# First full version of the gated cross-attention plus mixture-of-experts block, written with hand-placed semaphores over five engine queues and three SBUF phases

A Trainium2 kernel in raw Bass, reviewed for correctness before it was run.

## The reference

~~~python
import numpy as np
import jax
import jax.numpy as jnp
def _softmax(x, axis=-1):
    return jax.nn.softmax(x, axis=axis)
def _gelu(x):
    return jax.nn.gelu(x, approximate=True)
def _silu(x):
    return jax.nn.silu(x)
def _sigmoid(x):
    return jax.nn.sigmoid(x)
def _layernorm(x, axis=-1, eps=1e-05):
    m = jnp.mean(x, axis=axis, keepdims=True)
    v = jnp.var(x, axis=axis, keepdims=True)
    return (x - m) / jnp.sqrt(v + eps)
def _scatter_add(tgt, idx, src, axis=0):
    return tgt.at[idx].add(src)
def _segment_sum(src, seg, n):
    return jax.ops.segment_sum(src, seg, n)
kernel_name = 'mk_flamingo_gated_d1_seqx_r4_957b65'
def setup_inputs(seed: int=0):
    np.random.seed(seed)
    _w = jnp.asarray
    def _rec_inputs():
        import jax
        import jax.numpy as jnp
        _rk = jax.random.key(seed)
        x = -0.000125 + 0.9999 * jax.random.normal(jax.random.fold_in(_rk, 1), (4, 512, 512), jnp.float32)
        _lenS = 512 - jax.random.randint(jax.random.fold_in(_rk, 7), (4,), 0, max(1, 512 // 4) + 1, jnp.int32)
        _lenS2 = 1601 - jax.random.randint(jax.random.fold_in(_rk, 8), (4,), 0, max(1, 1601 // 4) + 1, jnp.int32)
        _ctx_2048P = jax.random.normal(jax.random.fold_in(_rk, 11), (4, 16, 512), jnp.float32)
        _ctx_2048c = jax.random.dirichlet(jax.random.fold_in(_rk, 511), 0.3 * jnp.ones((16,), jnp.float32), (4, 1601))
        _ctx_2048t = jnp.einsum('bsk,bkd->bsd', _ctx_2048c, _ctx_2048P)
        _ctx_2048t = _ctx_2048t * jax.lax.rsqrt(jnp.mean(jnp.square(_ctx_2048t)) + 1e-12) * 0.953939
        ctx_2048 = 1.72703e-05 + 1.00003 * (_ctx_2048t + 0.3 * jax.random.normal(jax.random.fold_in(_rk, 611), (4, 1601, 512), jnp.float32))
        _g = jax.random.normal(jax.random.fold_in(_rk, 9001), (2, 1), jnp.float32)
        _g = jnp.sign(_g) * jnp.maximum(jnp.abs(_g), 1.0) + (_g == 0) * 1.0
        g_xattn = _g[0]
        g_ffn = _g[1]
        return (x, ctx_2048, g_xattn, g_ffn)
    x, ctx_2048, g_xattn, g_ffn = _rec_inputs()
    def _L0_xattn_setup():
        import jax, jax.numpy as jnp
        import numpy as np
        DIM = 512
        NH = 16
        HD = DIM // NH
        EPS = 1e-06
        IMG_LEN = 257
        def rms_norm(x, w, eps=EPS):
            xf = x.astype(jnp.float32)
            y = xf * jax.lax.rsqrt(jnp.mean(xf * xf, axis=-1, keepdims=True) + eps)
            return y.astype(x.dtype) * w
        def linear(x, w, b):
            return jnp.einsum('blc,oc->blo', x, w) + b
        def attention(q, k, v):
            scale = 1.0 / jnp.sqrt(jnp.asarray(HD, q.dtype))
            scores = jnp.einsum('bqhd,bkhd->bhqk', q, k) * scale
            probs = jax.nn.softmax(scores, axis=-1)
            return jnp.einsum('bhqk,bkhd->bqhd', probs, v)
        key = jax.random.key(seed)
        ks = jax.random.split(key, 12)
        B, L = (2, 2048)
        s = 0.02
        inp = {'x': jax.random.normal(ks[0], (B, L, DIM), jnp.float32), 'context': jax.random.normal(ks[1], (B, 769, DIM), jnp.float32), 'q_w': jax.random.normal(ks[2], (DIM, DIM), jnp.float32) * s, 'q_b': jnp.zeros((DIM,), jnp.float32), 'k_w': jax.random.normal(ks[3], (DIM, DIM), jnp.float32) * s, 'k_b': jnp.zeros((DIM,), jnp.float32), 'v_w': jax.random.normal(ks[4], (DIM, DIM), jnp.float32) * s, 'v_b': jnp.zeros((DIM,), jnp.float32), 'k_img_w': jax.random.normal(ks[5], (DIM, DIM), jnp.float32) * s, 'k_img_b': jnp.zeros((DIM,), jnp.float32), 'v_img_w': jax.random.normal(ks[6], (DIM, DIM), jnp.float32) * s, 'v_img_b': jnp.zeros((DIM,), jnp.float32), 'o_w': jax.random.normal(ks[7], (DIM, DIM), jnp.float32) * s, 'o_b': jnp.zeros((DIM,), jnp.float32), 'norm_q_w': jnp.ones((DIM,), jnp.float32), 'norm_k_w': jnp.ones((DIM,), jnp.float32), 'norm_k_img_w': jnp.ones((DIM,), jnp.float32)}
        return inp
    _L0_xattn_all = _L0_xattn_setup()
    _L0_xattn_in = {k: v for k, v in _L0_xattn_all.items() if k in ('q_w', 'q_b', 'k_w', 'k_b', 'v_w', 'v_b', 'k_img_w', 'k_img_b', 'v_img_w', 'v_img_b', 'o_w', 'o_b', 'norm_q_w', 'norm_k_w', 'norm_k_img_w')}
    del _L0_xattn_all
    def _L0_ffn_setup():
        import jax, jax.numpy as jnp
        import numpy as np
        H = 512
        E = 8
        TOPK = 2
        I_MOE = 256
        I_SH = 1024
        def _silu_and_mul(gu):
            g, u = jnp.split(gu, 2, axis=-1)
            return jax.nn.silu(g) * u
        key = jax.random.key(seed)
        ks = jax.random.split(key, 6)
        s = lambda *sh: 1.0 / np.sqrt(sh[-2])
        hidden_states = jax.random.normal(ks[0], (2, 256, H), dtype=jnp.float32)
        w_gate = jax.random.normal(ks[1], (H, E), dtype=jnp.float32) * (1.0 / np.sqrt(H))
        w_gate_up = jax.random.normal(ks[2], (E, H, 2 * I_MOE), dtype=jnp.float32) * (1.0 / np.sqrt(H))
        w_down = jax.random.normal(ks[3], (E, I_MOE, H), dtype=jnp.float32) * (1.0 / np.sqrt(I_MOE))
        w_sh_gate_up = jax.random.normal(ks[4], (H, 2 * I_SH), dtype=jnp.float32) * (1.0 / np.sqrt(H))
        w_sh_down = jax.random.normal(ks[5], (I_SH, H), dtype=jnp.float32) * (1.0 / np.sqrt(I_SH))
        return {'hidden_states': hidden_states, 'w_gate': w_gate, 'w_gate_up': w_gate_up, 'w_down': w_down, 'w_sh_gate_up': w_sh_gate_up, 'w_sh_down': w_sh_down}
    _L0_ffn_all = _L0_ffn_setup()
    _L0_ffn_in = {k: v for k, v in _L0_ffn_all.items() if k in ('w_gate', 'w_gate_up', 'w_down', 'w_sh_gate_up', 'w_sh_down')}
    del _L0_ffn_all
    return {'x': x, 'ctx_2048': ctx_2048, 'g_xattn': g_xattn, 'g_ffn': g_ffn, 'L0_xattn_q_w': _L0_xattn_in['q_w'], 'L0_xattn_q_b': _L0_xattn_in['q_b'], 'L0_xattn_k_w': _L0_xattn_in['k_w'], 'L0_xattn_k_b': _L0_xattn_in['k_b'], 'L0_xattn_v_w': _L0_xattn_in['v_w'], 'L0_xattn_v_b': _L0_xattn_in['v_b'], 'L0_xattn_k_img_w': _L0_xattn_in['k_img_w'], 'L0_xattn_k_img_b': _L0_xattn_in['k_img_b'], 'L0_xattn_v_img_w': _L0_xattn_in['v_img_w'], 'L0_xattn_v_img_b': _L0_xattn_in['v_img_b'], 'L0_xattn_o_w': _L0_xattn_in['o_w'], 'L0_xattn_o_b': _L0_xattn_in['o_b'], 'L0_xattn_norm_q_w': _L0_xattn_in['norm_q_w'], 'L0_xattn_norm_k_w': _L0_xattn_in['norm_k_w'], 'L0_xattn_norm_k_img_w': _L0_xattn_in['norm_k_img_w'], 'L0_ffn_w_gate': _L0_ffn_in['w_gate'], 'L0_ffn_w_gate_up': _L0_ffn_in['w_gate_up'], 'L0_ffn_w_down': _L0_ffn_in['w_down'], 'L0_ffn_w_sh_gate_up': _L0_ffn_in['w_sh_gate_up'], 'L0_ffn_w_sh_down': _L0_ffn_in['w_sh_down']}
def reference(x, ctx_2048, g_xattn, g_ffn, L0_xattn_q_w, L0_xattn_q_b, L0_xattn_k_w, L0_xattn_k_b, L0_xattn_v_w, L0_xattn_v_b, L0_xattn_k_img_w, L0_xattn_k_img_b, L0_xattn_v_img_w, L0_xattn_v_img_b, L0_xattn_o_w, L0_xattn_o_b, L0_xattn_norm_q_w, L0_xattn_norm_k_w, L0_xattn_norm_k_img_w, L0_ffn_w_gate, L0_ffn_w_gate_up, L0_ffn_w_down, L0_ffn_w_sh_gate_up, L0_ffn_w_sh_down):
    import jax
    import jax.numpy as jnp
    def _L0_xattn_ref(x, context, q_w, q_b, k_w, k_b, v_w, v_b, k_img_w, k_img_b, v_img_w, v_img_b, o_w, o_b, norm_q_w, norm_k_w, norm_k_img_w):
        import jax, jax.numpy as jnp
        import numpy as np
        DIM = 512
        NH = 16
        HD = DIM // NH
        EPS = 1e-06
        IMG_LEN = 257
        def rms_norm(x, w, eps=EPS):
            xf = x.astype(jnp.float32)
            y = xf * jax.lax.rsqrt(jnp.mean(xf * xf, axis=-1, keepdims=True) + eps)
            return y.astype(x.dtype) * w
        def linear(x, w, b):
            return jnp.einsum('blc,oc->blo', x, w) + b
        def attention(q, k, v):
            scale = 1.0 / jnp.sqrt(jnp.asarray(HD, q.dtype))
            scores = jnp.einsum('bqhd,bkhd->bhqk', q, k) * scale
            probs = jax.nn.softmax(scores, axis=-1)
            return jnp.einsum('bhqk,bkhd->bqhd', probs, v)
        B, L, _ = x.shape
        ctx_img = context[:, :IMG_LEN]
        ctx_txt = context[:, IMG_LEN:]
        q = rms_norm(linear(x, q_w, q_b), norm_q_w).reshape(B, L, NH, HD)
        k = rms_norm(linear(ctx_txt, k_w, k_b), norm_k_w).reshape(B, -1, NH, HD)
        v = linear(ctx_txt, v_w, v_b).reshape(B, -1, NH, HD)
        k_img = rms_norm(linear(ctx_img, k_img_w, k_img_b), norm_k_img_w).reshape(B, -1, NH, HD)
        v_img = linear(ctx_img, v_img_w, v_img_b).reshape(B, -1, NH, HD)
        img_x = attention(q, k_img, v_img)
        txt_x = attention(q, k, v)
        out = (txt_x + img_x).reshape(B, L, DIM)
        return linear(out, o_w, o_b)
    def _L0_ffn_ref(hidden_states, w_gate, w_gate_up, w_down, w_sh_gate_up, w_sh_down):
        import jax, jax.numpy as jnp
        import numpy as np
        H = 512
        E = 8
        TOPK = 2
        I_MOE = 256
        I_SH = 1024
        def _silu_and_mul(gu):
            g, u = jnp.split(gu, 2, axis=-1)
            return jax.nn.silu(g) * u
        orig_shape = hidden_states.shape
        x = hidden_states.reshape(-1, orig_shape[-1])
        router_logits = x @ w_gate
        probs = jax.nn.softmax(router_logits, axis=-1)
        topk_w, topk_ids = jax.lax.top_k(probs, TOPK)
        topk_w = topk_w / jnp.sum(topk_w, axis=-1, keepdims=True)
        combine = jnp.sum(topk_w[..., None] * jax.nn.one_hot(topk_ids, E, dtype=x.dtype), axis=1)
        gu = jnp.einsum('th,ehf->etf', x, w_gate_up)
        act = _silu_and_mul(gu)
        eo = jnp.einsum('eti,eih->eth', act, w_down)
        routed = jnp.einsum('te,eth->th', combine, eo)
        shared = _silu_and_mul(x @ w_sh_gate_up) @ w_sh_down
        return (routed + shared).reshape(orig_shape)
    x = x + jnp.tanh(g_xattn[0]) * _L0_xattn_ref(_layernorm(x, axis=-1), ctx_2048, L0_xattn_q_w, L0_xattn_q_b, L0_xattn_k_w, L0_xattn_k_b, L0_xattn_v_w, L0_xattn_v_b, L0_xattn_k_img_w, L0_xattn_k_img_b, L0_xattn_v_img_w, L0_xattn_v_img_b, L0_xattn_o_w, L0_xattn_o_b, L0_xattn_norm_q_w, L0_xattn_norm_k_w, L0_xattn_norm_k_img_w)
    x = x + jnp.tanh(g_ffn[0]) * _L0_ffn_ref(_layernorm(x, axis=-1), L0_ffn_w_gate, L0_ffn_w_gate_up, L0_ffn_w_down, L0_ffn_w_sh_gate_up, L0_ffn_w_sh_down)
    return x
_drawn_inputs = setup_inputs
def setup_inputs(seed=0):
    import zlib
    import numpy as np
    out = dict(_drawn_inputs(seed))
    spreads = {'L0_xattn_q_b': (0.0, 0.365),
     'L0_xattn_k_b': (0.0, 0.8),
     'L0_xattn_v_b': (0.0, 0.1),
     'L0_xattn_k_img_b': (0.0, 0.8),
     'L0_xattn_v_img_b': (0.0, 0.1),
     'L0_xattn_o_b': (0.0, 0.1),
     'L0_xattn_norm_q_w': (1.0, 0.6),
     'L0_xattn_norm_k_w': (1.0, 0.6),
     'L0_xattn_norm_k_img_w': (1.0, 0.6)}
    factors = {}
    for name, (base, spread) in spreads.items():
        noise = np.random.default_rng([zlib.crc32(name.encode()), seed]).standard_normal(out[name].shape)
        drawn = base * np.exp(spread * noise) if base else spread * noise
        out[name] = jnp.asarray(drawn.astype(out[name].dtype))
    for name, factor in factors.items():
        out[name] = (out[name] * factor).astype(out[name].dtype)
    return out
~~~

## The kernel

A first version; none has passed the check yet.

The kernel computes the whole block in three phases separated by full barriers: projections and norms into DRAM scratch, attention per group of four heads, then the expert layer with the residual held in `acc`. Near-fp32 products come from splitting each operand into a rounded float32r high part and a remainder, and summing three matmuls. Row maxima enter the score matmul as four extra contraction rows, so one Exp per tile gives stable softmax weights for both the text and the image keys. Python queues record every instruction with handles, and each handle becomes a semaphore wait when the queue is flushed.

~~~python
import types
import numpy as np
from contextlib import ExitStack
import concourse.bass as bass
from concourse import mybir
F32 = mybir.dt.float32
F32R = mybir.dt.float32r
U32 = mybir.dt.uint32
ACT = mybir.ActivationFunctionType
ALU = mybir.AluOpType
AX = mybir.AxisListType
NB = 4
D = 512
LQ = 512
NTXT, NIMG = 1344, 257
NK = NTXT + NIMG
NKP = NK + 1
NKT = 13
SCALE = 1.0 / float(np.sqrt(np.float32(32.0)))
NE = 8
def bound(fn):
    if fn is None or not fn.__closure__:
        return fn
    cells = tuple(types.CellType(c.cell_contents) for c in fn.__closure__)
    return types.FunctionType(fn.__code__, fn.__globals__, fn.__name__, fn.__defaults__, cells)
class Queue:
    def __init__(self, sem):
        self.sem, self.n, self.ops = sem, 0, []
    def wait(self, *handles):
        self.ops.append((None, [h for h in handles if h is not None], None, 0))
    def do(self, fn, *waits, mark=True):
        self.ops.append((bound(fn), [h for h in waits if h is not None], self.sem if mark else None, 1))
        if mark:
            self.n += 1
            return (self.sem, self.n)
        return None
    def dma(self, slot, fn, *waits):
        self.ops.append((bound(fn), [h for h in waits if h is not None], slot.sem, 16))
        slot.n += 16
        return (slot.sem, slot.n)
    def flush(self, eng):
        seen = {}
        for fn, waits, sem, by in self.ops:
            for s, v in waits:
                if seen.get(id(s), 0) < v:
                    eng.wait_ge(s, v)
                    seen[id(s)] = v
            if fn is not None:
                ins = fn(eng)
                if sem is not None:
                    ins.then_inc(sem, by)
class Slot:
    def __init__(self, sem):
        self.sem, self.n = sem, 0
class Banks:
    def __init__(self, banks):
        self.banks, self.at, self.readers = banks, 0, [[] for _ in banks]
    def take(self):
        i = self.at % len(self.banks)
        self.at += 1
        r, self.readers[i] = self.readers[i], []
        return self.banks[i], i, r
    def read_by(self, i, handle):
        self.readers[i].append(handle)
def flamingo_program(nc, ap):
    ctx = ExitStack()
    with ctx:
        def sem(name):
            return ctx.enter_context(nc.semaphore(name))
        PE, DVE, ACTQ, POOL, SP = (Queue(sem(n)) for n in ("c_pe", "c_dve", "c_act", "c_pool", "c_sp"))
        slots = []
        def slot(name):
            slots.append(Slot(sem(name)))
            return slots[-1]
        def sb(stack, name, shape, dt):
            return stack.enter_context(nc.sbuf_tensor(name, shape, dt))
        ps = ctx.enter_context(nc.psum_tensor("ps", [128, 8, 512], F32))
        KHd = nc.dram_tensor("KHd", (NB, D, NKP), F32).ap()
        KLd = nc.dram_tensor("KLd", (NB, D, NKP), F32).ap()
        Vd = nc.dram_tensor("Vd", (NB, NK, D), F32).ap()
        QHd = nc.dram_tensor("QHd", (NB, D, LQ), F32).ap()
        QLd = nc.dram_tensor("QLd", (NB, D, LQ), F32).ap()
        def barrier():
            h = [(q.sem, q.n) for q in (PE, DVE, ACTQ, POOL) if q.n] + [(s.sem, s.n) for s in slots if s.n]
            for q in (PE, DVE, ACTQ, POOL, SP):
                q.wait(*h)
        def three(out, ah, al, bh, bl, first, last, *waits):
            PE.do(lambda e: e.matmul(out, ah, bh, start=first, stop=False), *waits, mark=False)
            PE.do(lambda e: e.matmul(out, ah, bl, start=False, stop=False), mark=False)
            return PE.do(lambda e: e.matmul(out, al, bh, start=False, stop=last), mark=last)
        ident = sb(ctx, "ident", [128, 128], F32)
        acc = sb(ctx, "acc", [128, 16, D], F32)
        tg = sb(ctx, "tg", [128, 2], F32)
        gin = sb(ctx, "gin", [128, 2], F32)
        s_c = slot("s_c")
        h_id = SP.dma(s_c, lambda e: e.dma_start(ident[:], ap["ident"]))
        SP.dma(s_c, lambda e: e.dma_start(gin[:, 0:1], ap["g_xattn"].partition_broadcast(128)))
        h_g = SP.dma(s_c, lambda e: e.dma_start(gin[:, 1:2], ap["g_ffn"].partition_broadcast(128)))
        h_tg = ACTQ.do(lambda e: e.activation(tg[:], gin[:], ACT.Tanh), h_g)
        p1 = ExitStack()
        bias = sb(p1, "bias", [128, 8, D], F32)
        QB, QNW, KB, KNW, VB, KIB, KINW, VIB = range(8)
        Wh = sb(p1, "Wh", [128, 5, 4, D], F32R)
        Wl = sb(p1, "Wl", [128, 5, 4, D], F32R)
        wraw = sb(p1, "wraw", [128, 4, D], F32)
        raw = sb(p1, "raw", [128, 2, 4, 256], F32)
        ch = sb(p1, "ch", [128, 2, 4, 256], F32R)
        cl = sb(p1, "cl", [128, 2, 4, 256], F32R)
        kf = sb(p1, "kf", [128, 3, D], F32)
        vf = sb(p1, "vf", [128, 3, D], F32)
        junk = sb(p1, "junk", [128, D], F32)
        sth = sb(p1, "sth", [128, 2, 4, 258], F32R)
        stl = sb(p1, "stl", [128, 2, 4, 258], F32R)
        xn = sb(p1, "xn", [128, 2, D], F32)
        st = sb(p1, "st", [128, 8, 8], F32)
        bst = sb(p1, "bst", [128, 2, 6], F32)
        mv = sb(p1, "mv", [128, 2, 2], F32)
        s_b, s_x, s_w = slot("s_b"), slot("s_x"), slot("s_w")
        s_raw = [slot(f"s_raw{i}") for i in range(2)]
        s_st = [slot(f"s_st{i}") for i in range(2)]
        s_v = [slot(f"s_v{i}") for i in range(3)]
        names = ["q_b", "norm_q_w", "k_b", "norm_k_w", "v_b", "k_img_b", "norm_k_img_w", "v_img_b"]
        for i, n in enumerate(names):
            h_bias = SP.dma(s_b, lambda e, i=i, n=n: e.dma_start(bias[:, i, :], ap[n].partition_broadcast(128)))
        xv = ap["x"].rearrange("b (t p) d -> p (b t) d", p=128)
        WQ, WK, WV, WKI, WVI = range(5)
        wsplit, wfree = {}, None
        def load_w(w, name):
            nonlocal wfree
            h = SP.dma(s_w, lambda e: e.dma_start(wraw[:], ap[name].rearrange("(k p) o -> p k o", p=128)), wfree)
            hh = ACTQ.do(lambda e: e.activation(Wh[:, w], wraw[:], ACT.Copy), h)
            hl = DVE.do(lambda e: e.tensor_sub(Wl[:, w], wraw[:], Wh[:, w].bitcast(F32)), h, hh)
            wfree = hl
            wsplit[w] = (hh, hl)
        load_w(WQ, "q_wT")
        h_x = []
        for b in range(NB):
            h_x.append(SP.dma(s_x, lambda e, b=b: e.dma_start(acc[:, 4 * b:4 * b + 4, :], xv[:, 4 * b:4 * b + 4, :])))
        h_x = [h_x[-1]] * NB
        for w, n in ((WK, "k_wT"), (WV, "v_wT"), (WKI, "k_img_wT"), (WVI, "v_img_wT")):
            load_w(w, n)
        mm, tr = Banks(range(0, 6)), Banks(range(6, 8))
        nst = 0
        st_last = [None] * 8
        def rms(src, rows, row_wait, nw):
            nonlocal nst
            r = nst % 8
            nst += 1
            a = ACTQ.do(lambda e: e.activation(junk[:rows], src, ACT.Square, accum_out=st[:rows, r, 0:1]),
                        row_wait, st_last[r], (ACTQ.sem, ACTQ.n) if ACTQ.n else None)
            b_ = DVE.do(lambda e: e.tensor_scalar(st[:rows, r, 1:2], st[:rows, r, 0:1], 1.0 / D, 1e-6, ALU.mult, ALU.add), a)
            c = ACTQ.do(lambda e: e.activation(st[:rows, r, 2:3], st[:rows, r, 1:2], ACT.Sqrt), b_)
            d = DVE.do(lambda e: e.reciprocal(st[:rows, r, 3:4], st[:rows, r, 2:3]), c)
            h = DVE.do(lambda e: e.scalar_tensor_tensor(src, src, st[:rows, r, 3:4], bias[:rows, nw, :], ALU.mult, ALU.mult), d)
            st_last[r] = h
            return h
        kf_free, vf_free = [None] * 3, [None] * 3
        st_free = [[] for _ in range(2)]
        nkf = nvf = 0
        def transposed(src, rows, src_wait, hi, lo, dst_waits, extra=False):
            bank, i, free = tr.take()
            for g in range(4):
                h = PE.do(lambda e, g=g: e.transpose(ps[:, bank, g * 128:g * 128 + rows], src[:, g * 128:g * 128 + 128], ident[:rows, :rows]),
                          src_wait, h_id, *free, mark=(g == 3))
            v = ps[:, bank, :].rearrange("p (g s) -> p g s", g=4)[:, :, 0:rows]
            a = ACTQ.do(lambda e: e.activation(hi, v, ACT.Copy), h, *dst_waits)
            d = DVE.do(lambda e: e.tensor_sub(lo, v, hi.bitcast(F32)), a, *dst_waits)
            tr.read_by(i, a)
            tr.read_by(i, d)
            return a, d, h
        xn_free = [None] * 2
        ch_free = [None] * 2
        q_pending = []
        q_done = []
        def finish_q(b, t, slot3, hnorm):
            s, c0 = (t // 2) % 2, 128 * (t % 2)
            a, d, ht = transposed(kf[:, slot3, :], 128, hnorm, sth[:, s, :, c0:c0 + 128], stl[:, s, :, c0:c0 + 128], st_free[s])
            kf_free[slot3] = ht
            q_done.extend([a, d])
            if t % 2:
                st_free[s] = []
                for src, dst in ((sth, QHd), (stl, QLd)):
                    st_free[s].append(POOL.dma(s_st[s], lambda e, src=src, dst=dst: e.dma_start(
                        dst[b].rearrange("(k p) s -> p k s", p=128)[:, :, 256 * s:256 * s + 256], src[:, s, :, 0:256].bitcast(F32)), *q_done))
                q_done.clear()
        for b in range(NB):
            for t in range(4):
                k = 4 * b + t
                xs = k % 2
                a = DVE.do(lambda e, k=k, xs=xs: e.bn_stats(bst[:, xs, :], acc[:, k, :]), h_x[b])
                a = DVE.do(lambda e, xs=xs: e.bn_aggr(mv[:, xs, :], bst[:, xs, :]), a)
                r = nst % 8
                nst += 1
                a = DVE.do(lambda e, xs=xs, r=r: e.tensor_scalar(st[:, r, 1:2], mv[:, xs, 1:2], 1e-5, None, ALU.add), a, st_last[r])
                c = ACTQ.do(lambda e, r=r: e.activation(st[:, r, 2:3], st[:, r, 1:2], ACT.Sqrt), a)
                d = DVE.do(lambda e, r=r: e.reciprocal(st[:, r, 3:4], st[:, r, 2:3]), c)
                d = DVE.do(lambda e, k=k, xs=xs, r=r: e.tensor_scalar(xn[:, xs, :], acc[:, k, :], mv[:, xs, 0:1], st[:, r, 3:4], ALU.subtract, ALU.mult), d, xn_free[xs])
                st_last[r] = d
                xh, xl = ch[:, xs, :, 0:128], cl[:, xs, :, 0:128]
                a, d, ht = transposed(xn[:, xs, :], 128, d, xh, xl, [ch_free[xs]])
                xn_free[xs] = ht
                if q_pending:
                    finish_q(*q_pending.pop())
                bank, i, free = mm.take()
                for kk in range(4):
                    hq = three(ps[:, bank, :], xh[:, kk], xl[:, kk], Wh[:, WQ, kk, :], Wl[:, WQ, kk, :], kk == 0, kk == 3, a, d, *wsplit[WQ], *free)
                ch_free[xs] = hq
                s3 = nkf % 3
                nkf += 1
                h = DVE.do(lambda e, s3=s3, bank=bank: e.tensor_tensor(kf[:, s3, :], ps[:, bank, :], bias[:, QB, :], ALU.add), hq, h_bias, kf_free[s3])
                mm.read_by(i, h)
                h = rms(kf[:, s3, :], 128, h, QNW)
                q_pending.append((b, t, s3, h))
        finish_q(*q_pending.pop())
        raw_free = [[] for _ in range(2)]
        ctf = ap["ctxT"]
        k_pending = []
        nchunk = 0
        def finish_k(b, c, j, rows, s, s3, hnorm, last, width):
            c0 = 128 * j
            a, d, ht = transposed(kf[:rows, s3, :], rows, hnorm, sth[:, s, :, c0:c0 + rows], stl[:, s, :, c0:c0 + rows], st_free[s])
            kf_free[s3] = ht
            k_done.extend([a, d])
            if c == 6:
                for q, dst in ((ACTQ, sth), (DVE, stl)):
                    if q is ACTQ:
                        k_done.append(q.do(lambda e, dst=dst: e.activation(dst[:, s, :, rows:rows + 1], dst[:, s, :, rows - 1:rows].bitcast(F32), ACT.Copy), a))
                    else:
                        k_done.append(q.do(lambda e, dst=dst: e.tensor_copy(dst[:, s, :, rows:rows + 1], dst[:, s, :, rows - 1:rows].bitcast(F32)), d))
            if last:
                st_free[s] = []
                for src, dst in ((sth, KHd), (stl, KLd)):
                    st_free[s].append(POOL.dma(s_st[s], lambda e, src=src, dst=dst: e.dma_start(
                        dst[b].rearrange("(k p) s -> p k s", p=128)[:, :, 256 * c:256 * c + width],
                        src[:, s, :, 0:width].bitcast(F32)), *k_done))
                k_done.clear()
        k_done = []
        for b in range(NB):
            for c in range(7):
                n = 256 if c < 6 else 65
                s = nchunk % 2
                nchunk += 1
                h = SP.dma(s_raw[s], lambda e, b=b, c=c, n=n, s=s: e.dma_start(
                    raw[:, s, :, 0:n], ctf[b].rearrange("(k p) s -> p k s", p=128)[:, :, 256 * c:256 * c + n]), *raw_free[s])
                hh = ACTQ.do(lambda e, n=n, s=s: e.activation(ch[:, s, :, 0:n], raw[:, s, :, 0:n], ACT.Copy), h, ch_free[s])
                hl = POOL.do(lambda e, n=n, s=s: e.tensor_tensor(cl[:, s, :, 0:n], raw[:, s, :, 0:n], ch[:, s, :, 0:n].bitcast(F32), ALU.subtract), h, hh, ch_free[s])
                raw_free[s] = [hh, hl]
                for j in range(2 if c < 6 else 1):
                    rows = 128 if c < 6 else 65
                    t = 2 * c + j
                    if t < 10:
                        parts = [(0, 128, WK, WV, KB, KNW, VB)]
                    elif t == 10:
                        parts = [(0, 64, WK, WV, KB, KNW, VB), (64, 128, WKI, WVI, KIB, KINW, VIB)]
                    else:
                        parts = [(0, rows, WKI, WVI, KIB, KINW, VIB)]
                    s3 = nkf % 3
                    nkf += 1
                    hk = []
                    for p0, p1_, wk, wv, kb, knw, vb in parts:
                        bank, i, free = mm.take()
                        for kk in range(4):
                            hm = three(ps[:rows, bank, :], ch[:, s, kk, 128 * j:128 * j + rows], cl[:, s, kk, 128 * j:128 * j + rows],
                                       Wh[:, wk, kk, :], Wl[:, wk, kk, :], kk == 0, kk == 3, hh, hl, *wsplit[wk], *free)
                        h = DVE.do(lambda e, s3=s3, bank=bank, p0=p0, p1_=p1_, kb=kb: e.tensor_tensor(
                            kf[p0:p1_, s3, :], ps[p0:p1_, bank, :], bias[p0:p1_, kb, :], ALU.add), hm, kf_free[s3])
                        mm.read_by(i, h)
                        hk.append(h)
                    if len(parts) == 2:
                        r = nst % 8
                        nst += 1
                        a = ACTQ.do(lambda e, s3=s3, r=r: e.activation(junk[:], kf[:, s3, :], ACT.Square, accum_out=st[:, r, 0:1]), hk[-1], st_last[r], (ACTQ.sem, ACTQ.n))
                        a = DVE.do(lambda e, r=r: e.tensor_scalar(st[:, r, 1:2], st[:, r, 0:1], 1.0 / D, 1e-6, ALU.mult, ALU.add), a)
                        a = ACTQ.do(lambda e, r=r: e.activation(st[:, r, 2:3], st[:, r, 1:2], ACT.Sqrt), a)
                        d = DVE.do(lambda e, r=r: e.reciprocal(st[:, r, 3:4], st[:, r, 2:3]), a)
                        for p0, p1_, nw in ((0, 64, KNW), (64, 128, KINW)):
                            hn = DVE.do(lambda e, s3=s3, r=r, p0=p0, p1_=p1_, nw=nw: e.scalar_tensor_tensor(
                                kf[p0:p1_, s3, :], kf[p0:p1_, s3, :], st[p0:p1_, r, 3:4], bias[p0:p1_, nw, :], ALU.mult, ALU.mult), d)
                        st_last[r] = hn
                    else:
                        hn = rms(kf[:rows, s3, :], rows, hk[-1], parts[0][5])
                    if k_pending:
                        finish_k(*k_pending.pop())
                    sv = nvf % 3
                    nvf += 1
                    for p0, p1_, wk, wv, kb, knw, vb in parts:
                        bank, i, free = mm.take()
                        for kk in range(4):
                            hm = three(ps[:rows, bank, :], ch[:, s, kk, 128 * j:128 * j + rows], cl[:, s, kk, 128 * j:128 * j + rows],
                                       Wh[:, wv, kk, :], Wl[:, wv, kk, :], kk == 0, kk == 3, *wsplit[wv], *free)
                        h = DVE.do(lambda e, sv=sv, bank=bank, p0=p0, p1_=p1_, vb=vb: e.tensor_tensor(
                            vf[p0:p1_, sv, :], ps[p0:p1_, bank, :], bias[p0:p1_, vb, :], ALU.add), hm, vf_free[sv])
                        mm.read_by(i, h)
                    vf_free[sv] = POOL.dma(s_v[sv], lambda e, b=b, t=t, rows=rows, sv=sv: e.dma_start(
                        Vd[b, 128 * t:128 * t + rows, :], vf[:rows, sv, :]), h)
                    ch_free[s] = hm
                    k_pending.append((b, c, j, rows, s, s3, hn, j == 1 or c == 6, n if c < 6 else 66))
        finish_k(*k_pending.pop())
        p1.close()
        barrier()
        p2 = ExitStack()
        Kst = [sb(p2, f"Kst{i}", [128, 4, NKP], F32R) for i in range(2)]
        Qst = [sb(p2, f"Qst{i}", [128, 4, LQ], F32R) for i in range(2)]
        Vg = [sb(p2, f"Vg{i}", [128, NKT, 128], F32) for i in range(2)]
        P = [sb(p2, f"P{i}", [128, 4, LQ], F32) for i in range(3)]
        aTh = sb(p2, "aTh", [128, 4, LQ], F32R)
        aTl = sb(p2, "aTl", [128, 4, LQ], F32R)
        Woh = sb(p2, "Woh", [128, 4, D], F32R)
        Wol = sb(p2, "Wol", [128, 4, D], F32R)
        woraw = sb(p2, "woraw", [128, 4, D], F32)
        obb = sb(p2, "obb", [128, D], F32)
        rt = sb(p2, "rt", [128, D], F32)
        ot = sb(p2, "ot", [128, D], F32)
        oi = sb(p2, "oi", [128, D], F32)
        ones = sb(p2, "ones", [128, 32], F32)
        mp = sb(p2, "mp", [128, 16, 4], F32)
        mx = sb(p2, "mx", [128, 16, 2], F32)
        mn = sb(p2, "mn", [128, 16, 4], F32R)
        mrow = sb(p2, "mrow", [16, LQ], F32R)
        ind = sb(p2, "ind", [128, NKP], F32)
        s_k2 = [slot(f"s_k2{i}") for i in range(2)]
        s_q2 = [slot(f"s_q2{i}") for i in range(2)]
        s_v2 = [slot(f"s_v2{i}") for i in range(2)]
        s_m2 = [slot(f"s_m2{i}") for i in range(2)]
        s_c2 = slot("s_c2")
        NG = 4 * NB
        kst_free = [[] for _ in range(2)]
        qst_free = [[] for _ in range(2)]
        vg_free = [[] for _ in range(2)]
        h_k, h_q, h_v = {}, {}, {}
        h_ind = SP.dma(s_c2, lambda e: e.dma_start(ind[96:100, :], ap["ind"]))
        def load_group(G):
            b, g, s = G // 4, G % 4, G % 2
            rows = slice(128 * g, 128 * g + 128)
            def head_rows(d):
                return d[b, rows, :].rearrange("(j p) s -> p j s", p=32)
            for p0, d in ((0, QHd), (32, QLd), (64, QHd)):
                h_q[G] = SP.dma(s_q2[s], lambda e, p0=p0, d=d: e.dma_start(Qst[s][p0:p0 + 32].bitcast(F32), head_rows(d)), *qst_free[s])
            for p0, d in ((0, KHd), (32, KHd), (64, KLd)):
                h_k[G] = SP.dma(s_k2[s], lambda e, p0=p0, d=d: e.dma_start(Kst[s][p0:p0 + 32].bitcast(F32), head_rows(d)), *kst_free[s])
            SP.dma(s_v2[s], lambda e: e.dma_start(
                Vg[s][:, 0:12, :], Vd[b, 0:1536, rows].rearrange("(t p) d -> p t d", p=128)), *vg_free[s])
            h_v[G] = SP.dma(s_v2[s], lambda e: e.dma_start(Vg[s][0:65, 12, :], Vd[b, 1536:NK, rows]))
        load_group(0)
        h_wo = SP.dma(s_c2, lambda e: e.dma_start(woraw[:], ap["o_wT"].rearrange("(k p) o -> p k o", p=128)))
        h_ob = SP.dma(s_c2, lambda e: e.dma_start(obb[:], ap["o_b"].partition_broadcast(128)))
        h_ind = h_wo = h_ob
        load_group(1)
        h_ones = DVE.do(lambda e: e.memset(ones[:], 1.0))
        hi_ = []
        for s in range(2):
            for j in range(4):
                hi_.append(ACTQ.do(lambda e, s=s, j=j: e.activation(Kst[s][96:100, j, :], ind[96:100, :], ACT.Copy), h_ind))
        h_indk = hi_[-1]
        a = ACTQ.do(lambda e: e.activation(Woh[:], woraw[:], ACT.Copy), h_wo)
        h_wos = DVE.do(lambda e: e.tensor_sub(Wol[:], woraw[:], Woh[:].bitcast(F32)), a)
        h_xb = []
        for k in range(16):
            h_xb.append(DVE.do(lambda e, k=k: e.scalar_tensor_tensor(acc[:, k, :], obb[:], tg[:, 0:1], acc[:, k, :], ALU.mult, ALU.add), h_ob, h_tg))
        ra, rb = Banks([0, 1]), Banks([2, 4])
        CH = [(0, 512), (512, 1024), (1024, NTXT), (NTXT, NKP)]
        mdone = {}
        def max_units(G):
            s = G % 2
            last = {}
            units = []
            for qt in range(4):
                for j in range(4):
                    for c, (c0, c1) in enumerate(CH):
                        def unit(qt=qt, j=j, c=c, c0=c0, c1=c1):
                            bank, i, free = ra.take()
                            h = PE.do(lambda e: e.matmul(ps[:, bank, 0:c1 - c0], Qst[s][0:96, j, 128 * qt:128 * qt + 128],
                                                         Kst[s][0:96, j, c0:c1], start=True, stop=True), h_k[G], h_q[G], *free)
                            h = DVE.do(lambda e: e.reduce_max(mp[:, 4 * qt + j, c:c + 1], ps[:, bank, 0:c1 - c0], AX.X), h, last.get("mpfree"))
                            ra.read_by(i, h)
                            last["h"] = h
                            last["pe"] = (PE.sem, PE.n)
                        units.append(unit)
            def rows_of_m():
                a = DVE.do(lambda e: e.tensor_reduce(mx[:, :, 0], mp[:, :, 0:3], axis=AX.X, op=ALU.max), last["h"], mdone.get(("mn", G - 1)))
                b_ = DVE.do(lambda e: e.tensor_copy(mx[:, :, 1], mp[:, :, 3]), last["h"])
                hs = []
                for k in range(2):
                    c = DVE.do(lambda e, k=k: e.tensor_scalar(mn[:, :, 2 * k], mx[:, :, k], -1.0, None, ALU.mult), a, b_)
                    hs.append(DVE.do(lambda e, k=k: e.scalar_tensor_tensor(mn[:, :, 2 * k + 1], mx[:, :, k], -1.0, mn[:, :, 2 * k].bitcast(F32), ALU.mult, ALU.subtract), c))
                bank, i, free = ra.take()
                for qt in range(4):
                    h = PE.do(lambda e, qt=qt: e.transpose(ps[0:16, bank, 128 * qt:128 * qt + 128],
                                                           mn[:, 4 * qt:4 * qt + 4, :].bitcast(F32), ident[:]), *hs, *free, mark=(qt == 3))
                mdone[("mn", G)] = h
                h = DVE.do(lambda e: e.tensor_copy(mrow[:], ps[0:16, bank, :]), h, mdone.get(("row", G - 1)))
                ra.read_by(i, h)
                for j in range(4):
                    mdone[G] = SP.dma(s_m2[s], lambda e, j=j: e.dma_start(Qst[s][96:100, j, :].bitcast(F32), mrow[4 * j:4 * j + 4, :].bitcast(F32)), h, *qst_free[s])
                mdone[("row", G)] = mdone[G]
            return units, rows_of_m
        p_free = [[] for _ in range(3)]
        npt = 0
        o_free = []
        units, rows = max_units(0)
        for u in units:
            u()
        rows()
        a_free = []
        for G in range(NG):
            b, g, s = G // 4, G % 4, G % 2
            if G + 1 < NG:
                units, rows = max_units(G + 1)
            else:
                units, rows = [], None
            pslot = {}
            hexp = {}
            def scores(kt):
                global_p = npt % 3
                pslot[kt] = global_p
                m = 128 if kt < 12 else 65
                hexp[kt] = []
                for pr in range(2):
                    bank, i, free = rb.take()
                    for jj in range(2):
                        j = 2 * pr + jj
                        h = PE.do(lambda e, j=j, jj=jj: e.matmul(ps[:m, bank + jj, :], Kst[s][0:100, j, 128 * kt:128 * kt + m], Qst[s][0:100, j, :],
                                                                 start=True, stop=True), h_k[G], h_q[G], h_indk, mdone[G], *free, mark=(jj == 1))
                    h = ACTQ.do(lambda e, pr=pr: e.activation(P[global_p][:m, 2 * pr:2 * pr + 2, :], ps[:m, bank:bank + 2, :], ACT.Exp, scale=SCALE),
                                h, *p_free[global_p])
                    rb.read_by(i, h)
                    hexp[kt].append(h)
                return h
            def weighted(kt, p0, p1_, first, last):
                pt = P[pslot[kt]]
                for bank in (6, 7):
                    for j in range(4):
                        w = Vg[s][p0:p1_, kt, 32 * j:32 * j + 32] if bank == 6 else ones[p0:p1_, :]
                        h = PE.do(lambda e, bank=bank, j=j, w=w: e.matmul(ps[32 * j:32 * j + 32, bank, :], w, pt[p0:p1_, j, :], start=first, stop=last,
                                                                          tile_position=(p0, 32 * j)),
                                  h_v[G], h_ones, *hexp[kt], *(o_free if first else []), mark=(bank == 7 and j == 3))
                p_free[pslot[kt]] = [h]
                return h
            nu = 0
            for kt in range(NKT + 1):
                if kt < NKT:
                    scores(kt)
                    npt += 1
                    if kt == NKT - 1:
                        kst_last = (PE.sem, PE.n)
                for _ in range(8):
                    if nu < len(units):
                        units[nu]()
                        nu += 1
                        if nu == len(units):
                            rows()
                if 1 <= kt <= 10:
                    weighted(kt - 1, 0, 128, kt == 1, False)
                if kt == 11:
                    h = weighted(10, 0, 64, False, True)
                    h1 = DVE.do(lambda e: e.reciprocal(rt[:], ps[:, 7, :]), h)
                    h2 = DVE.do(lambda e: e.tensor_tensor(ot[:], ps[:, 6, :], rt[:], ALU.mult), h1)
                    o_free = [h2]
                if kt == 12:
                    weighted(10, 64, 128, True, False)
                    weighted(11, 0, 128, False, False)
            h = weighted(12, 0, 65, False, True)
            vg_free[s] = [h]
            kst_free[s] = [kst_last]
            qst_free[s] = [kst_last]
            h1 = DVE.do(lambda e: e.reciprocal(rt[:], ps[:, 7, :]), h, h2)
            h3 = DVE.do(lambda e: e.tensor_tensor(oi[:], ps[:, 6, :], rt[:], ALU.mult), h1)
            o_free = [h3]
            h4 = DVE.do(lambda e: e.tensor_tensor(oi[:], oi[:], ot[:], ALU.add), h3)
            h5 = DVE.do(lambda e: e.tensor_copy(aTh[:, g, :], oi[:]), h4, *a_free)
            h6 = DVE.do(lambda e: e.tensor_sub(aTl[:, g, :], oi[:], aTh[:, g, :].bitcast(F32)), h5)
            if G + 2 < NG:
                load_group(G + 2)
            if g == 3:
                a_free = []
                for t in range(4):
                    bank, i, free = ra.take()
                    for kk in range(4):
                        h = three(ps[:, bank, :], aTh[:, kk, 128 * t:128 * t + 128], aTl[:, kk, 128 * t:128 * t + 128],
                                  Woh[:, kk, :], Wol[:, kk, :], kk == 0, kk == 3, h6, h_wos, *free)
                    k = 4 * b + t
                    d = DVE.do(lambda e, k=k, bank=bank: e.scalar_tensor_tensor(acc[:, k, :], ps[:, bank, :], tg[:, 0:1], acc[:, k, :], ALU.mult, ALU.add), h, h_xb[k])
                    ra.read_by(i, d)
                a_free = [h]
        p2.close()
        barrier()
        p3 = ExitStack()
        xTh = sb(p3, "xTh", [128, 4, 2048], F32R)
        xTl = sb(p3, "xTl", [128, 4, 2048], F32R)
        gur = [sb(p3, f"gur{i}", [128, 4, 512], F32) for i in range(1)]
        dnr = [sb(p3, f"dnr{i}", [128, 2, 512], F32) for i in range(1)]
        guh = [sb(p3, f"guh{i}", [128, 4, 512], F32R) for i in range(2)]
        gul = [sb(p3, f"gul{i}", [128, 4, 512], F32R) for i in range(2)]
        dnh = [sb(p3, f"dnh{i}", [128, 2, 512], F32R) for i in range(2)]
        dnl = [sb(p3, f"dnl{i}", [128, 2, 512], F32R) for i in range(2)]
        ah = [sb(p3, f"ah{i}", [128, 2, 512], F32R) for i in range(2)]
        al = [sb(p3, f"al{i}", [128, 2, 512], F32R) for i in range(2)]
        sg = sb(p3, "sg", [128, 2, 512], F32)
        af = sb(p3, "af", [128, 2, 512], F32)
        xn3 = sb(p3, "xn3", [128, 2, D], F32)
        gtr = sb(p3, "gtr", [128, 4, NE], F32)
        gth = sb(p3, "gth", [128, 4, NE], F32R)
        gtl = sb(p3, "gtl", [128, 4, NE], F32R)
        iot = sb(p3, "iot", [128, NE], F32)
        cmb = sb(p3, "cmb", [128, 16, NE], F32)
        st3 = sb(p3, "st3", [128, 16, 12], F32)
        lg = sb(p3, "lg", [128, 16, NE], F32)
        lm = sb(p3, "lm", [128, 16, NE], F32)
        li = sb(p3, "li", [128, 16, NE], U32)
        wt = sb(p3, "wt", [128, 16, 8], F32)
        s_c3, s_gu, s_out = slot("s_c3"), slot("s_gu"), slot("s_out")
        SP.dma(s_c3, lambda e: e.dma_start(iot[:], ap["iota8"]))
        h_gt = SP.dma(s_c3, lambda e: e.dma_start(gtr[:], ap["w_gate"].rearrange("(k p) n -> p k n", p=128)))
        a = ACTQ.do(lambda e: e.activation(gth[:], gtr[:], ACT.Copy), h_gt)
        h_gts = DVE.do(lambda e: e.tensor_sub(gtl[:], gtr[:], gth[:].bitcast(F32)), a)
        NX = 12
        raw3_free = []
        wx_free = [[], []]
        h_wx = {}
        def load_expert(x):
            nonlocal raw3_free
            s = x % 2
            if x < NE:
                h = SP.dma(s_gu, lambda e: e.dma_start(gur[0][:], ap["w_gate_up"][x].rearrange("(k p) f -> p k f", p=128)), *raw3_free)
                h = SP.dma(s_gu, lambda e: e.dma_start(dnr[0][:], ap["w_down"][x].rearrange("(k p) h -> p k h", p=128)))
            else:
                y = x - NE
                w = ap["w_sh_gate_up"].rearrange("(k p) f -> p k f", p=128)
                SP.dma(s_gu, lambda e: e.dma_start(gur[0][:, :, 0:256], w[:, :, 256 * y:256 * y + 256]), *raw3_free)
                SP.dma(s_gu, lambda e: e.dma_start(gur[0][:, :, 256:512], w[:, :, 1024 + 256 * y:1280 + 256 * y]))
                h = SP.dma(s_gu, lambda e: e.dma_start(dnr[0][:], ap["w_sh_down"][256 * y:256 * y + 256, :].rearrange("(k p) h -> p k h", p=128)))
            a = ACTQ.do(lambda e: e.activation(guh[s][:], gur[0][:], ACT.Copy), h, *wx_free[s])
            b_ = ACTQ.do(lambda e: e.activation(dnh[s][:], dnr[0][:], ACT.Copy), h)
            c = POOL.do(lambda e: e.tensor_tensor(gul[s][:], gur[0][:], guh[s][:].bitcast(F32), ALU.subtract), a, *wx_free[s])
            d = POOL.do(lambda e: e.tensor_tensor(dnl[s][:], dnr[0][:], dnh[s][:].bitcast(F32), ALU.subtract), b_)
            raw3_free = [a, b_, c, d]
            h_wx[x] = [a, b_, c, d]
        load_expert(0)
        tr3 = Banks([0, 1])
        h_xt, xn3_free, h_cmb = [], [None] * 2, []
        for k in range(16):
            xs = k % 2
            a = DVE.do(lambda e, k=k: e.bn_stats(st3[:, k, 0:6], acc[:, k, :]))
            a = DVE.do(lambda e, k=k: e.bn_aggr(st3[:, k, 6:8], st3[:, k, 0:6]), a)
            a = DVE.do(lambda e, k=k: e.tensor_scalar(st3[:, k, 8:9], st3[:, k, 7:8], 1e-5, None, ALU.add), a)
            c = ACTQ.do(lambda e, k=k: e.activation(st3[:, k, 9:10], st3[:, k, 8:9], ACT.Sqrt), a)
            d = DVE.do(lambda e, k=k: e.reciprocal(st3[:, k, 10:11], st3[:, k, 9:10]), c)
            d = DVE.do(lambda e, k=k, xs=xs: e.tensor_scalar(xn3[:, xs, :], acc[:, k, :], st3[:, k, 6:7], st3[:, k, 10:11], ALU.subtract, ALU.mult), d, xn3_free[xs])
            bank, i, free = tr3.take()
            for g in range(4):
                h = PE.do(lambda e, g=g, xs=xs, bank=bank: e.transpose(ps[:, bank, 128 * g:128 * g + 128], xn3[:, xs, 128 * g:128 * g + 128], ident[:]), d, *free, mark=(g == 3))
            xn3_free[xs] = h
            v = ps[:, bank, :].rearrange("p (g s) -> p g s", g=4)
            hi, lo = xTh[:, :, 128 * k:128 * k + 128], xTl[:, :, 128 * k:128 * k + 128]
            a = ACTQ.do(lambda e, hi=hi, v=v: e.activation(hi, v, ACT.Copy), h)
            d = DVE.do(lambda e, hi=hi, lo=lo, v=v: e.tensor_sub(lo, v, hi.bitcast(F32)), a)
            tr3.read_by(i, a)
            tr3.read_by(i, d)
            h_xt.append((a, d))
        lg3 = Banks([2, 3])
        for k in range(16):
            bank, i, free = lg3.take()
            for kk in range(4):
                h = three(ps[:, bank, 0:NE], xTh[:, kk, 128 * k:128 * k + 128], xTl[:, kk, 128 * k:128 * k + 128],
                          gth[:, kk, :], gtl[:, kk, :], kk == 0, kk == 3, *h_xt[k], h_gts, *free)
            d = DVE.do(lambda e, k=k, bank=bank: e.tensor_copy(lg[:, k, :], ps[:, bank, 0:NE]), h)
            lg3.read_by(i, d)
            d = DVE.do(lambda e, k=k: e.max(lm[:, k, :], lg[:, k, :]), d)
            d = DVE.do(lambda e, k=k: e.max_index(li[:, k, :], lm[:, k, :], lg[:, k, :]), d)
        h_li = d
        a = DVE.do(lambda e: e.tensor_sub(wt[:, :, 0], lm[:, :, 1], lm[:, :, 0]), h_li)
        c = ACTQ.do(lambda e: e.activation(wt[:, :, 1], wt[:, :, 0], ACT.Exp), a)
        a = DVE.do(lambda e: e.tensor_scalar(wt[:, :, 2], wt[:, :, 1], 1.0, None, ALU.add), c)
        a = DVE.do(lambda e: e.reciprocal(wt[:, :, 3], wt[:, :, 2]), a)
        a = DVE.do(lambda e: e.tensor_scalar(wt[:, :, 4], wt[:, :, 3], tg[:, 1:2], None, ALU.mult), a)
        a = DVE.do(lambda e: e.tensor_tensor(wt[:, :, 5], wt[:, :, 4], wt[:, :, 1], ALU.mult), a)
        a = DVE.do(lambda e: e.tensor_copy(wt[:, :, 6:8], li[:, :, 0:2]), a, h_li)
        for k in range(16):
            d = DVE.do(lambda e, k=k: e.tensor_scalar(lg[:, k, :], iot[:], wt[:, k, 7:8], wt[:, k, 5:6], ALU.is_equal, ALU.mult), a, h_gt)
            d = DVE.do(lambda e, k=k: e.tensor_scalar(cmb[:, k, :], iot[:], wt[:, k, 6:7], wt[:, k, 4:5], ALU.is_equal, ALU.mult), d)
            d = DVE.do(lambda e, k=k: e.tensor_tensor(cmb[:, k, :], cmb[:, k, :], lg[:, k, :], ALU.add), d)
        h_cmb = d
        up3, dn3 = Banks([0, 1, 2, 3, 4]), Banks([5, 6, 7])
        first_waits = [h for pair in h_xt for h in pair] + [h_cmb]
        a_free3 = [[], []]
        sg_free, af_free = [None] * 2, [[] for _ in range(2)]
        pend = None
        acc_last = [None] * 16
        nstep = 0
        def down(x, tb, s, hact):
            w = x % 2
            for t in range(4):
                bank, i, free = dn3.take()
                k = 4 * tb + t
                for kk in range(2):
                    h = three(ps[:, bank, :], ah[s][:, kk, 128 * t:128 * t + 128], al[s][:, kk, 128 * t:128 * t + 128],
                              dnh[w][:, kk, :], dnl[w][:, kk, :], kk == 0, kk == 1, *hact, *h_wx[x], *free)
                sc = cmb[:, k, x:x + 1] if x < NE else tg[:, 1:2]
                d = DVE.do(lambda e, k=k, bank=bank, sc=sc: e.scalar_tensor_tensor(acc[:, k, :], ps[:, bank, :], sc, acc[:, k, :], ALU.mult, ALU.add), h, acc_last[k])
                dn3.read_by(i, d)
                acc_last[k] = d
            a_free3[s] = [h]
            if tb == 3:
                wx_free[w] = [h]
                if x + 2 < NX:
                    load_expert(x + 2)
            if x == NX - 1:
                for t in range(4):
                    k = 4 * tb + t
                    SP.dma(s_out, lambda e, k=k: e.dma_start(ap["out"].rearrange("b (t p) d -> p (b t) d", p=128)[:, k, :], acc[:, k, :]), acc_last[k])
        load_expert(1)
        for x in range(NX):
            w = x % 2
            for tb in range(4):
                s = nstep % 2
                nstep += 1
                hact = []
                for f in range(2):
                    got = []
                    for half in range(2):
                        bank, i, free = up3.take()
                        c0 = 256 * half + 128 * f
                        for kk in range(4):
                            h = three(ps[:, bank, :], guh[w][:, kk, c0:c0 + 128], gul[w][:, kk, c0:c0 + 128],
                                      xTh[:, kk, 512 * tb:512 * tb + 512], xTl[:, kk, 512 * tb:512 * tb + 512], kk == 0, kk == 3,
                                      *h_wx[x], *first_waits, *free)
                        got.append((bank, i, h))
                    (bg, ig, hg), (bu, iu, hu) = got
                    a = ACTQ.do(lambda e, f=f, bg=bg: e.activation(sg[:, f, :], ps[:, bg, :], ACT.Silu), hg, sg_free[f])
                    up3.read_by(ig, a)
                    d = DVE.do(lambda e, f=f, bu=bu: e.tensor_tensor(af[:, f, :], sg[:, f, :], ps[:, bu, :], ALU.mult), a, hu, *af_free[f])
                    up3.read_by(iu, d)
                    sg_free[f] = d
                    c = ACTQ.do(lambda e, f=f, s=s: e.activation(ah[s][:, f, :], af[:, f, :], ACT.Copy), d, *a_free3[s])
                    g_ = DVE.do(lambda e, f=f, s=s: e.tensor_sub(al[s][:, f, :], af[:, f, :], ah[s][:, f, :].bitcast(F32)), c, *a_free3[s])
                    af_free[f] = [g_]
                    hact += [c, g_]
                if pend:
                    down(*pend)
                pend = (x, tb, s, hact)
        down(*pend)
        SP.wait((s_out.sem, s_out.n))
        for s in slots:
            SP.wait((s.sem, s.n))
        block = ctx.enter_context(nc.Block())
        @block.tensor
        def _(e):
            PE.flush(e)
        @block.vector
        def _(e):
            DVE.flush(e)
        @block.scalar
        def _(e):
            ACTQ.flush(e)
        @block.gpsimd
        def _(e):
            POOL.flush(e)
        @block.sync
        def _(e):
            SP.flush(e)
        p3.close()
def kernel(**inputs):
    import concourse.bacc as _bacc
    from concourse.bass_utils import run_bass_kernel_spmd as _run
    def X(n):
        return np.asarray(inputs[n])
    c = X("ctx_2048")
    ctxT = np.ascontiguousarray(np.concatenate([c[:, NIMG:], c[:, :NIMG]], axis=1).transpose(0, 2, 1))
    ind = np.zeros((4, NKP), np.float32)
    ind[0:2, :NTXT] = 1.0
    ind[2:4, NTXT:] = 1.0
    arrays = {
        "x": X("x"), "ctxT": ctxT, "g_xattn": X("g_xattn"), "g_ffn": X("g_ffn"),
        "ident": np.eye(128, dtype=np.float32), "ind": ind,
        "iota8": np.ascontiguousarray(np.broadcast_to(np.arange(8, dtype=np.float32), (128, 8))),
        "w_gate": X("L0_ffn_w_gate"), "w_gate_up": X("L0_ffn_w_gate_up"), "w_down": X("L0_ffn_w_down"),
        "w_sh_gate_up": X("L0_ffn_w_sh_gate_up"), "w_sh_down": X("L0_ffn_w_sh_down"),
    }
    for n in ("q_b", "k_b", "v_b", "k_img_b", "v_img_b", "o_b", "norm_q_w", "norm_k_w", "norm_k_img_w"):
        arrays[n] = X("L0_xattn_" + n)
    for n in ("q_w", "k_w", "v_w", "k_img_w", "v_img_w", "o_w"):
        arrays[n + "T"] = np.ascontiguousarray(X("L0_xattn_" + n).T)
    nc = _bacc.Bacc("TRN2", target_bir_lowering=False, num_devices=1)
    ins, ap = {}, {}
    for name, a in arrays.items():
        a = np.ascontiguousarray(a)
        ins["in_" + name] = a
        ap[name] = nc.dram_tensor("in_" + name, a.shape, mybir.dt.from_np(a.dtype), kind="ExternalInput").ap()
    ap["out"] = nc.dram_tensor("out_0", (NB, LQ, D), F32, kind="ExternalOutput").ap()
    flamingo_program(nc, ap)
    r = _run(nc, [ins], core_ids=[0])
    return r.results[0]["out_0"]
~~~

## The check

The check is the build for the chip, then a run in the instruction-level simulator with its race detector on. The run must end, and the outputs must be finite and agree with the reference within bounds. The ways it can end:

A. it passes
B. a data race: two accesses to the same memory (SBUF, PSUM or DRAM) that nothing orders, a PSUM bank conflict among them
C. a semaphore race: a wait that different increments can meet, or an increment or clear that is not ordered with a wait and can change what the wait sees
D. deadlock or hang: instructions wait on each other for ever, whether the build finds the cycle, the simulator stops, or the run times out
E. NaN or inf turns up in an output or on the way
F. wrong values: finite, but they differ from the reference by more than the check allows
G. a read of memory that was never written or still holds another tile's data, or an access out of bounds
H. the build refuses the kernel: no space, an operand or instruction that the hardware rules do not allow, or a check of the builder such as low-precision accumulation
I. the chip stops the program with an error

## The review, before the run

**Deadlock.** Every handle names an operation recorded earlier, and each queue is flushed in that order. The wait graph therefore cannot close a cycle. `barrier()` waits on the totals of four engines and all slots.

**Space.** Phase 1 takes about 166 KB per partition, phase 2 about 164 KB and phase 3 about 160 KB. `acc`, `ident` and small tiles add 33 KB. The worst case is near 199,600 bytes, under the 208 KiB usable. PSUM is exactly eight banks.

**PSUM.**
- Each `take()` returns the previous readers, and the first matmul waits on them.
- In `transposed` the DVE subtract waits for the ACT copy of the same bank.
- Banks 6 and 7 reopen only after `o_free`, and `start=first` is issued per 32-partition quadrant, so each group clears only its own bits.
- The phase 3 reuse of banks 0 to 3 is covered by `first_waits`.

**Buffer reuse in SBUF.**
- `kf` has three slots and one pending finish, and `kf_free` is the transpose that read it.
- `P` has three slots. Tile 10 is consumed twice, and the later handle replaces `p_free` before slot 13 % 3 = 1 comes round again.
- `Kst` and `Qst` wait for `kst_last`.
- `ah` and `al` wait for the down matmuls two steps back.
- `guh` is reloaded only after the expert's last down product.
- Same-engine reuse of `oi`, `rt` and `mp` is covered because a later DVE wait carries a higher count.

**Layouts and uninitialised reads.**
- 1344 + 257 = 1601 keys, and the duplicated last key fills column 1601 so the moving width stays even.
- The text/image seam falls at row 64 of tile 10, and the code splits there.
- All 1602 columns of `KHd` are written, `Vg` row use stops at 65 in tile 12, and `ind` fills rows 96 to 99.
- The top-2 weights equal the renormalised softmax.

**Numerics.** High plus low parts in three products keep about twice the float32r mantissa, and the negated maximum is split the same way. Nothing here suggests a large error.

**DMA semaphores.** Several slots carry more than one DMA in flight. Most waits use the total: `h_x = [h_x[-1]] * NB`, `h_ind = h_wo = h_ob`, and the last handle of `h_q`, `h_k`, `h_v` and `s_gu`.

Two places use a partial count:
- `h_id` is 16 out of 48 on `s_c`. PE first waits on a DVE handle, which follows an ACT Sqrt queued behind the Tanh that waits for 48. All three increments therefore precede this wait.
- `st_free[s]` holds two handles on one semaphore. `st_free[s].append(POOL.dma(s_st[s], ...` runs twice, for `sth` and `stl`, with no wait between the two. The next user passes `*dst_waits`, and `flush` emits a wait for 16 and then one for 32.

The second place deserves the least trust. At batch 1, t = 0, ACT waits for `s_st[0] >= 16` while both stores from batch 0 may still be in flight. Either store can supply that 16. The page "DMA: Bandwidth & Descriptors" of the Trainium skill says that DMAs are not completed in FIFO order, and asks for one semaphore per in-flight transfer. The following wait for 32 protects the data, so no bytes are corrupted. The intermediate wait itself is still ambiguous. The pattern recurs on every chunk of the K loop, with partial values 48, 80 and so on. A detector that treats one queue's DMAs as ordered would let it pass.

**Build.** Three items remain open:
- `Qst` and `Kst` are filled by DMA through `.bitcast(F32)` and then read as float32r by matmul. A producer-rounding check could object.
- The transpose of `mn[:, 4 * qt:4 * qt + 4, :]` has a three-dimensional input.
- Stationary widths of 65 are odd.

Chances: A 0.27, B 0.08, C 0.42, D 0.01, E 0.02, F 0.05, G 0.02, H 0.12, I 0.01.
Forecast: C

## The result

The version failed with a semaphore race.

~~~text
SemaphoreRace: Activation (I-16797) waits for semaphore $111 s_st0 >= 16, which can be met by Pool (I-18777) (incremented it to 16) and also by Pool (I-18778) (incremented it to 32): on hardware the wait may pass after either.
~~~

## The repair

A later version passed the same check. Against the failing version:

~~~diff
--- before.py
+++ after.py
@@ -96,6 +96,7 @@
         h_id = SP.dma(s_c, lambda e: e.dma_start(ident[:], ap["ident"]))
         SP.dma(s_c, lambda e: e.dma_start(gin[:, 0:1], ap["g_xattn"].partition_broadcast(128)))
         h_g = SP.dma(s_c, lambda e: e.dma_start(gin[:, 1:2], ap["g_ffn"].partition_broadcast(128)))
+        h_id = h_g
         h_tg = ACTQ.do(lambda e: e.activation(tg[:], gin[:], ACT.Tanh), h_g)
         p1 = ExitStack()
         bias = sb(p1, "bias", [128, 8, D], F32)
@@ -178,10 +179,9 @@
             kf_free[slot3] = ht
             q_done.extend([a, d])
             if t % 2:
-                st_free[s] = []
                 for src, dst in ((sth, QHd), (stl, QLd)):
-                    st_free[s].append(POOL.dma(s_st[s], lambda e, src=src, dst=dst: e.dma_start(
-                        dst[b].rearrange("(k p) s -> p k s", p=128)[:, :, 256 * s:256 * s + 256], src[:, s, :, 0:256].bitcast(F32)), *q_done))
+                    st_free[s] = [POOL.dma(s_st[s], lambda e, src=src, dst=dst: e.dma_start(
+                        dst[b].rearrange("(k p) s -> p k s", p=128)[:, :, 256 * s:256 * s + 256], src[:, s, :, 0:256].bitcast(F32)), *q_done)]
                 q_done.clear()
         for b in range(NB):
             for t in range(4):
@@ -228,11 +228,10 @@
                     else:
                         k_done.append(q.do(lambda e, dst=dst: e.tensor_copy(dst[:, s, :, rows:rows + 1], dst[:, s, :, rows - 1:rows].bitcast(F32)), d))
             if last:
-                st_free[s] = []
                 for src, dst in ((sth, KHd), (stl, KLd)):
-                    st_free[s].append(POOL.dma(s_st[s], lambda e, src=src, dst=dst: e.dma_start(
+                    st_free[s] = [POOL.dma(s_st[s], lambda e, src=src, dst=dst: e.dma_start(
                         dst[b].rearrange("(k p) s -> p k s", p=128)[:, :, 256 * c:256 * c + width],
-                        src[:, s, :, 0:width].bitcast(F32)), *k_done))
+                        src[:, s, :, 0:width].bitcast(F32)), *k_done)]
                 k_done.clear()
         k_done = []
         for b in range(NB):
~~~

## Which parts matter

Each of these was run through the same check:

- only the part of the repair at lines 99 to 99 (from `h_tg = ACTQ.do(lambda e: e.activation(tg[:], gin[:], ACT.Tanh), h_g)`) of the failing version: failed with a semaphore race, as before
- only the part of the repair at lines 181 to 184 (from `st_free[s] = []`) of the failing version: failed with a semaphore race, as before
- only the part of the repair at lines 231 to 235 (from `st_free[s] = []`) of the failing version: failed with a semaphore race, as before
- the repair without its part at lines 99 to 99 (from `h_tg = ACTQ.do(lambda e: e.activation(tg[:], gin[:], ACT.Tanh), h_g)`) of the failing version: passed the check
- the repair without its part at lines 181 to 184 (from `st_free[s] = []`) of the failing version: failed with a semaphore race, as before
- the repair without its part at lines 231 to 235 (from `st_free[s] = []`) of the failing version: failed with a semaphore race, as before

## Why

**The lines.** `finish_q` sends two stores on one semaphore and keeps both handles: `st_free[s].append(POOL.dma(s_st[s], lambda e, src=src, dst=dst: e.dma_start(`. The loop around it runs once for `sth` and once for `stl`. Both stores wait only on `q_done`, so nothing orders the second behind the first. `finish_k` has the same shape.

**The arithmetic.**
- For b = 0, t = 1, `s, c0 = (t // 2) % 2, 128 * (t % 2)` gives s = 0. `Queue.dma` adds 16 per store, so `st_free[0]` holds 16 for `sth` and 32 for `stl`.
- The next use of slot 0 is b = 1, t = 0. `transposed` passes `st_free[s]` as `dst_waits`, and the ACT copy takes them with `h, *dst_waits`. The DVE subtract takes them too.
- In `flush`, the test `if seen.get(id(s), 0) < v:` drops a wait only when an equal or larger one came earlier. The list runs 16, then 32, so ACT emits `wait_ge` for 16 and then for 32.
- The wait for 16 can be met by either store. That is the tool's sentence: one Pool instruction "incremented it to 16" and another "incremented it to 32". They are the first two increments of `s_st0`, so they are the `QHd` and `QLd` stores of b = 0.

**The pattern continues.** Slot 0 gets eight stores in the Q loop and ends at 128. Its partial waits are 16, 48 and 80 there. The Q loop's last pair leaves a wait for 112 to the first K chunk on that slot, and the K stores then leave 144, 176 and so on.

**The repair.** Both `st_free` hunks replace the append with a fresh one-element list, so only the second store's handle survives. The wait for 16 disappears and the wait for 32 stays. A count of 32 needs both stores. The next pair cannot raise the count early, because its stores wait on the ACT and DVE operations that had themselves waited for 32.

Both hunks are needed. Each alone failed with a semaphore race, and the repair without either one failed too. The messages of those runs are not printed, so the wait each one stopped at is not shown.

**Cure or silence.** The copy and the subtract already followed the wait for 32 directly. The hunks therefore remove a redundant, ambiguous wait and leave the order of data accesses as it was.

**Unrelated.** `h_id = h_g` plays no part: alone it failed, and the repair without it passed. The partial wait on `s_c` was already closed. PE first waits for a DVE result behind an ACT Sqrt, which is queued after the Tanh that waits for 48.

**Not settled.** Making `flush` keep only the largest value per semaphore would remove the same waits (not run).

## On a chip

By the code this fault would corrupt nothing on a chip: `flush` emits the wait for 32 right after the wait for 16 and before the instruction that overwrites `sth` or `stl`. The Trainium skill's page "DMA: Bandwidth & Descriptors" does say that two DMAs in flight on one semaphore can fill each other's count, so the 16 taken alone would prove nothing; a kernel that relied on it could overwrite a buffer still being read.

## The review in hindsight

The forecast was right, and the decisive step was following `st_free[s]` into `flush`: "`flush` emits a wait for 16 and then one for 32", with the observation that either store can supply the 16. It named the slot, the batch and tile, and the engine before any run. It also saw that the wait for 32 protects the data and still did not take that as a pass.

Its clearing of `h_id` held up: the repair without `h_id = h_g` passed.

One detail is wrong. It says the pattern recurs "on every chunk of the K loop, with partial values 48, 80 and so on". Those values belong to the Q loop. Each slot has 128 by the end of Q, so the K loop waits for 112 first and then 144 onward. Counting stores per slot would have shown this.

The open build items, bitcast DMA fills, the three-dimensional input of the `mn` transpose and odd widths, came to nothing, since the repaired version keeps them and passed.

## What to carry to other kernels

When several DMAs share one semaphore, wait for the total after the last of them, and check that any later DMA on that semaphore is issued by an engine already ordered behind that wait or behind all the increments it counts. Keeping the earlier handles in a free list can emit an intermediate wait that another transfer can meet, and the check rejected it here even though a larger wait follows at once. Look through every list of handles for two DMA handles on one semaphore, and repair every copy of the pattern: here the Q and K loops each failed the check on their own. The partial count of `h_id` passed here because PE is already ordered behind all three increments; check that ordering before leaving a partial count.
